# A change to a kernel

A Trainium2 kernel in raw Bass. Each change is traced through the code before it is run; then its result is given, and at the end why.

## The inputs

From the reference program:

~~~python
kernel_name = 'mk_conv_seq_d2_conv_nchw256_r2_a24d8c'
~~~

The reference program's inputs, by name, type and shape:

~~~text
x: float32 [8, 128, 32, 32]
L0_conv_theta_w: float32 [128, 128]
L0_conv_theta_b: float32 [128]
L0_conv_phi_w: float32 [128, 128]
L0_conv_phi_b: float32 [128]
L0_conv_g_w: float32 [128, 128]
L0_conv_g_b: float32 [128]
L0_conv_wz_w: float32 [128, 128]
L0_conv_wz_b: float32 [128]
L0_conv_w: float32 []
L1_conv_Wq: float32 [16, 128]
L1_conv_bq: float32 [16]
L1_conv_Wk: float32 [16, 128]
L1_conv_bk: float32 [16]
L1_conv_Wv: float32 [128, 128]
L1_conv_bv: float32 [128]
L1_conv_gamma: float32 []
L1_conv_Wf: float32 [128, 256]
L1_conv_bf: float32 [128]
~~~

## The kernel

This version passes the check below.

~~~python
from contextlib import ExitStack
import concourse.bass as bass
from concourse import mybir
B, C, N, CK = 8, 128, 1024, 16
P = 128
HALF = N // 2
TPB = HALF // P
KT = N // P
CPB = 4
ROW = 32
KROWS = 3 * ROW
BLOCKS = []
for _i in range(B + 2):
    if _i < B:
        BLOCKS.append((0, _i, 0))
    _between = [(1, _i - 2, 1)] if 0 <= _i - 2 else []
    _second = [(0, _i, 1)] if _i < B else []
    BLOCKS += _second + _between if _i == B - 1 else _between + _second
    if 0 <= _i - 1 < B:
        BLOCKS.append((1, _i - 1, 0))
UNITS = TPB * len(BLOCKS)
PERIOD = 16
LOOP_FROM, LOOP_TRIPS = 20, 5
LOOP_TO = LOOP_FROM + PERIOD * LOOP_TRIPS
LAST_STEP = UNITS + 5
def block_index(layer, b, h):
    return BLOCKS.index((layer, b, h))
def _schedule():
    at = {k: ([], []) for k in range(LAST_STEP)}
    def put(k, when, *groups):
        at[k][when].extend(groups)
    for n in range(4):
        put(n, 1, ("g", 0, n))
    put(5, 0, ("theta", 1, 0))
    put(5, 1, ("theta", 1, 1))
    put(6, 1, ("phi", 1, 0))
    put(7, 0, ("phi", 1, 1))
    put(8, 0, ("y", 0, 0))
    put(8, 1, ("g", 1, 0))
    put(9, 1, ("g", 1, 1))
    put(10, 0, ("z", 0, 0))
    put(10, 1, ("g", 1, 2))
    put(11, 0, ("setup", 0, 0))
    put(11, 1, ("g", 1, 3))
    put(12, 0, ("y", 0, 1))
    put(12, 1, ("qk", 0, 0))
    put(13, 1, ("z", 0, 1))
    put(14, 1, ("qk", 0, 1))
    put(15, 1, ("f", 0, 0))
    put(16, 0, ("theta", 2, 0))
    put(16, 1, ("v", 0, 0))
    put(17, 0, ("theta", 2, 1))
    put(17, 1, ("v", 0, 1))
    put(18, 0, ("phi", 2, 0))
    put(18, 1, ("v", 0, 2))
    put(19, 0, ("phi", 2, 1))
    put(19, 1, ("v", 0, 3))
    for i in range(2, B):
        k = LOOP_FROM + PERIOD * (i - 2)
        put(k, 0, ("y", i - 1, 0))
        put(k, 1, ("f", i - 2, 1))
        put(k + 1, 0, ("g", i, 0))
        put(k + 1, 1, ("z", i - 1, 0))
        put(k + 2, 0, ("g", i, 1))
        put(k + 2, 1, ("y", i - 1, 1))
        put(k + 3, 0, ("g", i, 2))
        put(k + 3, 1, ("g", i, 3))
        put(k + 4, 1, ("z", i - 1, 1))
        put(k + 5, 0, ("r", i - 2, 0))
        if i == B - 1:
            continue
        put(k + 6, 1, ("f", i - 1, 0))
        put(k + 7, 1, ("qk", i - 1, 0))
        put(k + 9, 1, ("qk", i - 1, 1))
        put(k + 11, 0, ("theta", i + 1, 0))
        put(k + 11, 1, ("r", i - 2, 1))
        put(k + 12, 0, ("theta", i + 1, 1))
        put(k + 13, 0, ("phi", i + 1, 0))
        put(k + 14, 0, ("phi", i + 1, 1))
        put(k + 8, 1, ("v", i - 1, 0))
        put(k + 10, 1, ("v", i - 1, 1))
        put(k + 14, 1, ("v", i - 1, 2))
        put(k + 15, 1, ("v", i - 1, 3))
    t = LOOP_FROM + PERIOD * (B - 3)
    put(t + 6, 1, ("f", B - 2, 0))
    put(t + 7, 1, ("qk", B - 2, 0))
    put(t + 9, 1, ("qk", B - 2, 1))
    put(t + 10, 1, ("y", B - 1, 0))
    put(t + 11, 0, ("v", B - 2, 0))
    put(t + 11, 1, ("v", B - 2, 1))
    put(t + 12, 0, ("z", B - 1, 0))
    put(t + 12, 1, ("v", B - 2, 2))
    put(t + 13, 0, ("f", B - 2, 1))
    put(t + 13, 1, ("v", B - 2, 3))
    put(t + 14, 1, ("y", B - 1, 1))
    put(t + 15, 1, ("r", B - 3, 1))
    put(t + 16, 0, ("z", B - 1, 1))
    put(t + 16, 1, ("qk", B - 1, 0))
    put(t + 17, 1, ("f", B - 1, 0))
    put(t + 18, 1, ("qk", B - 1, 1))
    put(t + 19, 1, ("r", B - 2, 0))
    for n in range(4):
        put(t + 20 + n, 1, ("v", B - 1, n))
    put(t + 23, 1, ("r", B - 2, 1))
    put(t + 24, 1, ("f", B - 1, 1))
    put(t + 27, 1, ("r", B - 1, 0))
    put(t + 30, 1, ("r", B - 1, 1))
    return at
SCHEDULE = _schedule()
ORDER = {}
for _k in range(LAST_STEP):
    for _g in SCHEDULE[_k][0] + SCHEDULE[_k][1]:
        ORDER[_g] = len(ORDER)
LOOP_GROUPS = sum(len(SCHEDULE[k][0] + SCHEDULE[k][1]) for k in range(LOOP_FROM))
GROUPS_PER_PERIOD = sum(len(SCHEDULE[k][0] + SCHEDULE[k][1]) for k in range(LOOP_FROM, LOOP_FROM + PERIOD))
HURRIED = {0: (6, 6, 7, 7), 1: (10, 10, 11, 11), 30: (126, 126, 127, 127), 31: (128, 128, 130, 131)}
VALUE_STEPS = [HURRIED.get(gb, tuple(TPB * gb + 6 + c for c in range(CPB))) for gb in range(len(BLOCKS))]
SPLIT_V = {k: (b, n // 2) for k in range(LAST_STEP) for kind, b, n in SCHEDULE[k][0] + SCHEDULE[k][1]
           if kind == "v" and n % 2 == 1 and not (n == 1 and LOOP_FROM <= k < LOOP_TO)}
SPLIT_V.update({LOOP_FROM + PERIOD * i + 14: (i + 1, 0) for i in range(LOOP_TRIPS)})
SPLIT_X = {3: 1, 14: 2, **{LOOP_FROM + PERIOD * (i - 2) + 9: i + 1 for i in range(2, B - 1)}}
KEEP_X = {0: 0, 5: 1, **{LOOP_FROM + PERIOD * (i - 2) + 5: i for i in range(2, B)}}
LOAD_X = {0: 1, 6: 2, **{LOOP_FROM + PERIOD * (i - 2) + 7: i + 1 for i in range(2, B - 1)}}
WARM_UP = 9
W_THETA, W_PHI, W_G, W_Z, W_F2, W_F1, W_V, W_Q = range(0, 8 * P, P)
W_K = W_Q + CK
W_COLS = 7 * P + 2 * CK
SPLIT_COLS = 5 * P
def build(nc, x, weights_t, columns, qk_bias, g_bias, gates, out):
    f32, f32r = mybir.dt.float32, mybir.dt.float32r
    ALU, ACT, AX = mybir.AluOpType, mybir.ActivationFunctionType, mybir.AxisListType
    with ExitStack() as ctx:
        def sb(name, shape, dt=f32):
            return ctx.enter_context(nc.sbuf_tensor(name, shape, dt))
        def sem(name):
            return ctx.enter_context(nc.semaphore(name))
        w_all = sb("w_all", [P, W_COLS])
        w_parts = sb("w_parts", [P, 2, SPLIT_COLS], f32r)
        w_hi, w_lo = w_parts[:, 0, :], w_parts[:, 1, :]
        wqk = sb("wqk", [P, 4, ROW])
        wqk_hi = sb("wqk_hi", [P, P], f32r)
        wqk_lo = sb("wqk_lo", [P, P], f32r)
        wv = sb("wv", [P, P])
        wv_parts = sb("wv_parts", [P, 2, P], f32r)
        f_bias = sb("f_bias", [P, 1])
        g_bias_rows = sb("g_bias_rows", [P, P])
        col = sb("col", [P, 5])
        qk_b = sb("qk_b", [P, 2])
        gate = sb("gate", [P, 2])
        keep = sb("keep", [P, 2])
        ident = sb("ident", [P, P])
        ones = sb("ones", [P, P])
        ones_r = sb("ones_r", [P, P], f32r)
        zero = sb("zero", [P, 1])
        warm = sb("warm", [P, 1])
        x_raw = sb("x_raw", [P, N])
        x_hi = sb("x_hi", [P, N], f32r)
        x_lo = sb("x_lo", [P, N], f32r)
        x_keep_0 = sb("x_keep_0", [P, N])
        x_keep = sb("x_keep", [P, N])
        theta_hi = sb("theta_hi", [P, N], f32r)
        theta_lo = sb("theta_lo", [P, N], f32r)
        phi_hi = sb("phi_hi", [P, N], f32r)
        phi_lo = sb("phi_lo", [P, N], f32r)
        proj_full = sb("proj_full", [P, 2, HALF])
        values_full = sb("values_full", [P, N])
        g_hi = sb("g_hi", [P, N], f32r)
        g_lo = sb("g_lo", [P, N], f32r)
        v_hi = sb("v_hi", [P, N], f32r)
        v_lo = sb("v_lo", [P, N], f32r)
        q_op = sb("q_op", [KROWS, N], f32r)
        k_op = sb("k_op", [KROWS, N], f32r)
        probs = sb("probs", [P, 2, N])
        pt_hi = sb("pt_hi", [P, 2, KT, HALF], f32r)
        pt_lo = sb("pt_lo", [P, 2, KT, HALF], f32r)
        neg_max = sb("neg_max", [P, 4])
        row_sum = sb("row_sum", [P, 4, TPB])
        r_inv = sb("r_inv", [P, 4, TPB])
        r_hi = sb("r_hi", [P, TPB], f32r)
        r_lo = sb("r_lo", [P, TPB])
        diag_hi = sb("diag_hi", [P, HALF], f32r)
        diag_lo = sb("diag_lo", [P, HALF], f32r)
        r_rows = sb("r_rows", [P, HALF])
        ut = sb("ut", [P, 2, HALF])
        y_full = sb("y_full", [P, HALF])
        y_hi = sb("y_hi", [P, HALF], f32r)
        y_lo = sb("y_lo", [P, HALF], f32r)
        z_full = sb("z_full", [P, HALF])
        z_hi = sb("z_hi", [P, N], f32r)
        z_lo = sb("z_lo", [P, N], f32r)
        f_part = sb("f_part", [P, N])
        o_sb = sb("o_sb", [P, N])
        g_hi_0 = sb("g_hi_0", [P, N], f32r)
        g_lo_0 = sb("g_lo_0", [P, N], f32r)
        def theta_of(b):
            return (v_hi, v_lo) if b == 0 else (theta_hi, theta_lo)
        def phi_of(b):
            return (z_hi, z_lo) if b == 0 else (phi_hi, phi_lo)
        def g_of(b):
            return (g_hi_0, g_lo_0) if b == 0 else (g_hi, g_lo)
        def q_of(b):
            return {B - 2: theta_lo, B - 1: theta_hi}.get(b, q_op)
        def k_of(b):
            return {B - 2: phi_lo, B - 1: phi_hi}.get(b, k_op)
        def v_of(b):
            return {B - 2: (x_hi, x_lo), B - 1: (g_hi, g_lo)}.get(b, (v_hi, v_lo))
        def f_of(b):
            return x_keep_0 if b == B - 2 else f_part
        scores = ctx.enter_context(nc.psum_tensor("scores", [P, 2, N], f32))
        trans = ctx.enter_context(nc.psum_tensor("trans", [P, N], f32))
        accum = ctx.enter_context(nc.psum_tensor("accum", [P, HALF], f32))
        misc = ctx.enter_context(nc.psum_tensor("misc", [P, HALF], f32))
        weights_loaded = sem("weights_loaded")
        rest_loaded = sem("rest_loaded")
        small_loaded = sem("small_loaded")
        x_loaded = sem("x_loaded")
        ident_ready = sem("ident_ready")
        consts_ready = sem("consts_ready")
        zero_ready = sem("zero_ready")
        w_split = sem("w_split")
        rest_split = sem("rest_split")
        wqk_made = sem("wqk_made")
        wqk_split = sem("wqk_split")
        setup_done = sem("setup_done")
        wv_split = sem("wv_split")
        x_split = sem("x_split")
        x_kept = sem("x_kept")
        scores_ready = sem("scores_ready")
        max_ready = sem("max_ready")
        probs_ready = sem("probs_ready")
        trans_ready = sem("trans_ready")
        pt_hi_ready = sem("pt_hi_ready")
        pt_lo_ready = sem("pt_lo_ready")
        pv_done = sem("pv_done")
        accum_drained = sem("accum_drained")
        r_inv_ready = sem("r_inv_ready")
        misc_ready = sem("misc_ready")
        misc_drained = sem("misc_drained")
        qk_hi_ready = sem("qk_hi_ready")
        k_copied = sem("k_copied")
        q_lo_ready = sem("q_lo_ready")
        proj_split = sem("proj_split")
        first_ready = sem("first_ready")
        first_hi = sem("first_hi")
        x_first = [sem("x_first_0"), sem("x_first_1")]
        x_first_hi = sem("x_first_hi")
        r_split = sem("r_split")
        keep_made = sem("keep_made")
        diag_ready = sem("diag_ready")
        g_biased = sem("g_biased")
        v_copied = sem("v_copied")
        g_split = sem("g_split")
        v_split = sem("v_split")
        y_split = sem("y_split")
        z_split = sem("z_split")
        out_ready = sem("out_ready")
        stored = [sem("stored_0"), sem("stored_1")]
        def units(k, it):
            return k + 1 + PERIOD * it
        def banks(k, bank, it):
            return 2 * k + bank + 1 + 2 * PERIOD * it
        def blocks(gb, it):
            return gb + 1 + (PERIOD // TPB) * it
        def chunks(gb, c, it):
            return CPB * gb + c + 1 + PERIOD * it
        def groups(group, it):
            n = ORDER[group]
            if not isinstance(it, int) and n < LOOP_GROUPS:
                kind, b, h = group
                n = max(n, ORDER[kind, b + 1, h] - GROUPS_PER_PERIOD)
            return n + 1 + GROUPS_PER_PERIOD * it
        def halves(b, h, it, each=1):
            return each * (2 * b + h + 1) + 2 * each * it
        def projection(kind, b, h, it):
            return 8 * b + 4 * (kind == "phi") + 2 * h + 2 + 8 * it
        def out_count(gb, it):
            return sum(1 for n in range(gb + 1) if BLOCKS[n][0] == 1) + 2 * it
        def cols(h):
            return slice(h * HALF, (h + 1) * HALF)
        def f(ap):
            return ap.bitcast(f32)
        def steps(engine, emit):
            for k in range(LOOP_FROM):
                emit(k, 0)
            with engine.Fori(0, LOOP_TRIPS) as it:
                for k in range(LOOP_FROM, LOOP_FROM + PERIOD):
                    emit(k, it)
            for k in range(LOOP_TO, LAST_STEP):
                emit(k, 0)
        def slot(gb):
            layer, _, h = BLOCKS[gb]
            return 2 * layer + h
        def last_of_slot(gb):
            layer, b, h = BLOCKS[gb]
            return block_index(layer, b - 1, h) if b else gb - PERIOD // TPB
        def result_of(gb):
            return scores[:, 0, 0:HALF] if gb == len(BLOCKS) - 1 else accum[:, :]
        def drained_block(k):
            ended = [gb for gb in range(len(BLOCKS)) if VALUE_STEPS[gb][-1] == k - 1]
            return ended[0] if ended else None
        def quarter_free(engine, kind, b, h, it):
            if kind == "g" and b == 1:
                engine.wait_ge(g_split, halves(0, h, it, 2))
            elif kind == "g" and b > 1:
                engine.wait_ge(v_split, halves(b - 2, h, it, 2))
            elif kind == "v" and b < B - 1:
                engine.wait_ge(g_split, halves(b + 1, h, it, 2))
            elif kind == "v":
                engine.wait_ge(v_split, halves(b - 1, h, it, 2))
        def value_quarter(quarter):
            full = values_full[:, :].rearrange("p (q n c) -> p q n c", q=4, n=2)
            main, cross = (misc[:, :].rearrange("p (n s c) -> p n s c", n=2, s=2)[:, :, s, :] for s in (0, 1))
            return full[:, quarter, :, :], main, cross
        def summed_block(k):
            gb, off = divmod(k - 5, TPB)
            return gb if off == 0 and 0 <= gb < len(BLOCKS) else None
        block = ctx.enter_context(nc.Block())
        @block.sync
        def _(sp):
            for h in range(2):
                sp.dma_start(x_raw[:, cols(h)], x[0, :, cols(h)]).then_inc(x_first[h], 16)
            sp.dma_start(col[:, :], columns).then_inc(small_loaded, 16)
            sp.dma_start(qk_b[:, :], qk_bias).then_inc(small_loaded, 16)
            sp.dma_start(gate[:, :], gates.partition_broadcast(P)).then_inc(small_loaded, 16)
            sp.dma_start(g_bias_rows[:, :], g_bias.partition_broadcast(P)).then_inc(small_loaded, 16)
            sp.dma_start(w_all[:, 2 * P:W_COLS], weights_t[:, 2 * P:W_COLS]).then_inc(rest_loaded, 16)
            def emit(k, it):
                if k in LOAD_X:
                    b = LOAD_X[k]
                    sp.wait_ge(x_kept, b + it)
                    sp.dma_start(x_raw[:, :], x[b + it]).then_inc(x_loaded, 16)
                gb = drained_block(k)
                if gb is not None and BLOCKS[gb][0] == 1:
                    _, b, h = BLOCKS[gb]
                    sp.wait_ge(out_ready, out_count(gb, it))
                    sp.dma_start(out[b + it, :, cols(h)], o_sb[:, cols(h)]).then_inc(stored[h], 16)
            steps(sp, emit)
            for h in range(2):
                sp.wait_ge(stored[h], 16 * B)
        @block.tensor
        def _(pe):
            def three(dst, hi_l, lo_l, hi_r, lo_r):
                nc.tensor.matmul(dst, hi_l, hi_r, start=True, stop=False)
                nc.tensor.matmul(dst, hi_l, lo_r, start=False, stop=False)
                return nc.tensor.matmul(dst, lo_l, hi_r, start=False, stop=True)
            def unit_scores(k, it):
                layer, b, h = BLOCKS[k // TPB]
                t = k % TPB
                if k >= 2:
                    pe.wait_ge(probs_ready, units(k - 2, it))
                if k == 0:
                    pe.wait_ge(proj_split, 6)
                elif t == 0 and layer == 0:
                    pe.wait_ge(proj_split, projection("phi", b, 1, it))
                if t == 0 and layer == 1:
                    pe.wait_ge(misc_drained, groups(("qk", b, 1), it))
                    pe.wait_ge(k_copied, halves(b, 1, it))
                for half in range(2):
                    if k == 0 and half == 1:
                        pe.wait_ge(proj_split, 8)
                    dst = scores[:, k % 2, cols(half)]
                    if layer == 0:
                        queries = slice(TPB * h + t, N, KT)
                        (t_hi, t_lo), (p_hi, p_lo) = theta_of(b), phi_of(b)
                        last = three(dst, t_hi[:, queries], t_lo[:, queries], p_hi[:, cols(half)], p_lo[:, cols(half)])
                    else:
                        q0 = h * HALF + t * P
                        last = nc.tensor.matmul(dst, q_of(b)[0:KROWS, q0:q0 + P], k_of(b)[0:KROWS, cols(half)],
                                                start=True, stop=True)
                last.then_inc(scores_ready, 1)
            def unit_transposes(k, it):
                pe.wait_ge(probs_ready, units(k, it))
                for bank in range(2):
                    if k >= 1:
                        pe.wait_ge(pt_lo_ready, banks(k - 1, bank, it))
                    for n in range(4 * bank, 4 * bank + 4):
                        last = nc.tensor.transpose(trans[:, n * P:(n + 1) * P], probs[:, k % 2, n * P:(n + 1) * P],
                                                   ident[:, :])
                    last.then_inc(trans_ready, 1)
            def value_chunk(gb, c, it):
                layer, b, h = BLOCKS[gb]
                hi, lo = g_of(b) if layer == 0 else v_of(b)
                last_block = gb == len(BLOCKS) - 1
                if c == 0:
                    if not last_block:
                        pe.wait_ge(pt_lo_ready, banks(TPB * gb + TPB - 1, 1, it))
                    pe.wait_ge(g_split if layer == 0 else v_split, halves(b, 1, it, 2))
                    if gb and not last_block:
                        pe.wait_ge(accum_drained, blocks(gb - 1, it))
                tiles, queries = range(2 * c, 2 * c + 2), slice(0, HALF)
                if last_block:
                    pair, part = divmod(c, 2)
                    pe.wait_ge(pt_lo_ready, banks(TPB * gb + 2 * pair + 1, part, it))
                    tiles, queries = range(4 * part, 4 * part + 4), slice(pair * 2 * P, (pair + 1) * 2 * P)
                dst = result_of(gb)[:, queries]
                for n in tiles:
                    tile = slice(n * P, (n + 1) * P)
                    p_hi, p_lo = pt_hi[:, gb % 2, n, queries], pt_lo[:, gb % 2, n, queries]
                    nc.tensor.matmul(dst, hi[:, tile], p_hi, start=(n == 0), stop=False)
                    nc.tensor.matmul(dst, hi[:, tile], p_lo, start=False, stop=False)
                    last = nc.tensor.matmul(dst, lo[:, tile], p_hi, start=False, stop=(n == KT - 1))
                last.then_inc(pv_done, 1)
            def small(group, it):
                kind, b, h = group
                if ORDER[group]:
                    pe.wait_ge(misc_drained, ORDER[group] + GROUPS_PER_PERIOD * it)
                if kind in ("theta", "phi"):
                    w0 = W_THETA if kind == "theta" else W_PHI
                    pe.wait_ge(x_split, 2 * (b + 1) + 2 * it)
                    last = three(misc[:, :], w_hi[:, w0:w0 + P], w_lo[:, w0:w0 + P], x_hi[:, cols(h)], x_lo[:, cols(h)])
                elif kind in ("g", "v"):
                    if kind == "g":
                        pe.wait_ge(x_split, 2 * (b + 1) + 2 * it)
                        m_hi, m_lo, w = x_hi, x_lo, w_parts[:, :, W_G:W_G + P]
                    else:
                        pe.wait_ge(z_split, halves(b, h // 2, it, 2))
                        m_hi, m_lo, w = z_hi, z_lo, wv_parts[:, :, :]
                    for n in range(2):
                        tile = slice((2 * h + n) * P, (2 * h + n + 1) * P)
                        c0 = 2 * n * P
                        nc.tensor.matmul(misc[:, c0:c0 + 2 * P], m_hi[:, tile], w, start=True, stop=False)
                        last = nc.tensor.matmul(misc[:, c0:c0 + P], m_lo[:, tile], w[:, 0, :], start=False, stop=True)
                elif kind == "y":
                    pe.wait_ge(accum_drained, blocks(block_index(0, b, h), it))
                    for n in range(4):
                        last = nc.tensor.transpose(misc[:, n * P:(n + 1) * P], ut[:, h, n * P:(n + 1) * P], ident[:, :])
                elif kind == "z":
                    pe.wait_ge(y_split, halves(b, h, it, 2))
                    last = three(misc[:, :], w_hi[:, W_Z:W_Z + P], w_lo[:, W_Z:W_Z + P], y_hi[:, :], y_lo[:, :])
                elif kind == "qk":
                    pe.wait_ge(z_split, halves(b, h, it, 2))
                    last = three(misc[:, :], wqk_hi[:, :], wqk_lo[:, :], z_hi[:, cols(h)], z_lo[:, cols(h)])
                elif kind == "f":
                    last = three(misc[:, :], w_hi[:, W_F2:W_F2 + P], w_lo[:, W_F2:W_F2 + P],
                                 z_hi[:, cols(h)], z_lo[:, cols(h)])
                elif kind == "r":
                    pe.wait_ge(diag_ready, 2 * out_count(block_index(1, b, h), it))
                    nc.tensor.matmul(misc[:, :], ones_r[:, :], diag_hi[:, :], start=True, stop=False)
                    last = nc.tensor.matmul(misc[:, :], ones_r[:, :], diag_lo[:, :], start=False, stop=True)
                else:
                    pe.wait_ge(consts_ready, 3)
                    nc.tensor.matmul(misc[:, 0:P], w_all[:, W_V:W_V + P], w_all[:, W_F1:W_F1 + P], start=True, stop=True)
                    last = nc.tensor.matmul(misc[:, P:P + 1], w_all[:, W_F1:W_F1 + P], col[:, 3:4],
                                            start=True, stop=True)
                last.then_inc(misc_ready, 1)
            pe.wait_ge(consts_ready, 2)
            for _ in range(WARM_UP):
                nc.tensor.matmul(misc[:, :], ones_r[:, :], ones_r[:, :].unsqueeze(1).broadcast_to([P, 4, P]),
                                 start=True, stop=True)
            pe.wait_ge(w_split, 2)
            for h in range(2):
                pe.wait_ge(x_split, h + 1)
                for i, w0 in enumerate((W_THETA, W_PHI)):
                    three(scores[:, i, cols(h)], w_hi[:, w0:w0 + P], w_lo[:, w0:w0 + P],
                          x_hi[:, cols(h)], x_lo[:, cols(h)]).then_inc(first_ready, 1)
            def emit(k, it):
                if 0 <= k < UNITS:
                    unit_scores(k, it)
                if k == 0:
                    pe.wait_ge(rest_split, 2)
                    pe.wait_ge(ident_ready, 2)
                if k == 12:
                    pe.wait_ge(wqk_split, 2)
                if k == 16:
                    pe.wait_ge(wv_split, 2)
                before, after = SCHEDULE[k]
                for group in before:
                    small(group, it)
                for gb in range(len(BLOCKS)):
                    for c in range(CPB):
                        if VALUE_STEPS[gb][c] == k:
                            value_chunk(gb, c, it)
                for group in after:
                    small(group, it)
                if 0 <= k - 1 < UNITS:
                    unit_transposes(k - 1, it)
            steps(pe, emit)
        @block.scalar
        def _(act):
            act.dma_start(w_all[:, 0:2 * P], weights_t[:, 0:2 * P]).then_inc(weights_loaded, 16)
            act.wait_ge(consts_ready, 1)
            nc.scalar.activation(warm[:, :], ones[:, 0:1], ACT.Exp)
            for h in range(2):
                act.wait_ge(x_first[h], 16)
                nc.scalar.activation(x_hi[:, cols(h)], x_raw[:, cols(h)], ACT.Copy).then_inc(x_first_hi, 1)
            act.wait_ge(small_loaded, 64)
            for n, (h, i) in enumerate(((0, 0), (0, 1), (1, 0), (1, 1))):
                act.wait_ge(first_ready, n + 1)
                hi, _ = theta_of(0) if i == 0 else phi_of(0)
                nc.scalar.activation(hi[:, cols(h)], scores[:, i, cols(h)], ACT.Identity,
                                     bias=col[:, i:i + 1]).then_inc(first_hi, 1)
            def unit_exp(k, it):
                gb, t = divmod(k, TPB)
                act.wait_ge(max_ready, units(k, it))
                if k >= 2:
                    act.wait_ge(trans_ready, banks(k - 2, 1, it))
                if t == 0 and gb >= 5:
                    act.wait_ge(r_inv_ready, blocks(last_of_slot(gb), it))
                nc.scalar.activation(probs[:, k % 2, :], scores[:, k % 2, :], ACT.Exp, bias=neg_max[:, k % 4:k % 4 + 1],
                                     accum_out=row_sum[:, slot(gb), t:t + 1]).then_inc(probs_ready, 1)
            def unit_hi(k, it):
                gb, t = divmod(k, TPB)
                for bank in range(2):
                    act.wait_ge(trans_ready, banks(k, bank, it))
                    if t == 0 and bank == 0 and gb >= 2:
                        act.wait_ge(pv_done, chunks(gb - 2, CPB - 1, it))
                    nc.scalar.activation(pt_hi[:, gb % 2, 4 * bank:4 * bank + 4, t * P:(t + 1) * P],
                                         trans[:, cols(bank)].rearrange("p (n q) -> p n q", n=4),
                                         ACT.Copy).then_inc(pt_hi_ready, 1)
            def small(group, it):
                kind, b, h = group
                if kind not in ("theta", "phi", "v", "qk", "f", "r"):
                    return
                act.wait_ge(misc_ready, groups(group, it))
                if kind == "v":
                    quarter, main, _ = value_quarter(h)
                    if h % 2 == 0:
                        quarter_free(act, kind, b, h // 2, it)
                    nc.scalar.activation(quarter, main, ACT.Copy).then_inc(v_copied, 1)
                    return
                if kind in ("theta", "phi"):
                    c = 0 if kind == "theta" else 1
                    if projection(kind, b, h, 0) > 4:
                        act.wait_ge(proj_split, projection(kind, b, h, it) - 4)
                    nc.scalar.activation(proj_full[:, h, :], misc[:, :], ACT.Identity,
                                         bias=col[:, c:c + 1]).then_inc(misc_drained, 1)
                elif kind == "qk":
                    q, k = q_of(b), k_of(b)
                    nc.scalar.activation(q[0:KROWS, cols(h)], misc[0:KROWS, :], ACT.Identity,
                                         bias=qk_b[0:KROWS, 0:1]).then_inc(qk_hi_ready, 1)
                    nc.scalar.activation(k[0:ROW, cols(h)], misc[KROWS:P, :], ACT.Identity,
                                         bias=qk_b[KROWS:P, 0:1]).then_inc(qk_hi_ready, 1)
                elif kind == "f":
                    if b > 0 and b != B - 2:
                        last = (1, b - 2 if b == B - 1 else b - 1, h)
                        act.wait_ge(out_ready, out_count(block_index(*last), it))
                    if (b, h) == (0, 0):
                        act.wait_ge(setup_done, 1)
                    nc.scalar.activation(f_of(b)[:, cols(h)], misc[:, :], ACT.Identity,
                                         bias=f_bias[:, :]).then_inc(misc_drained, 1)
                else:
                    nc.scalar.activation(r_rows[:, :], misc[:, :], ACT.Copy).then_inc(misc_drained, 1)
            def keep_x(b, it):
                act.wait_ge(x_split, 2 * b + 2 + 2 * it)
                if b >= 2:
                    act.wait_ge(misc_drained, groups(("z", b - 1, 1), it))
                dst = x_keep_0 if b == 0 else x_keep
                nc.scalar.activation(dst[:, :], x_raw[:, :], ACT.Identity, scale=keep[:, 0:1],
                                     bias=keep[:, 1:2]).then_inc(x_kept, 1)
            def emit(k, it):
                gb = drained_block(k)
                if gb is not None and BLOCKS[gb][0] == 0:
                    _, b, h = BLOCKS[gb]
                    act.wait_ge(pv_done, chunks(gb, CPB - 1, it))
                    if b > 0:
                        act.wait_ge(misc_ready, groups(("y", b - 1, h), it))
                    nc.scalar.activation(ut[:, h, :], accum[:, :], ACT.Copy).then_inc(accum_drained, 1)
                if 0 <= k - 2 < UNITS:
                    unit_hi(k - 2, it)
                if 0 <= k - 1 < UNITS:
                    unit_exp(k - 1, it)
                for group in SCHEDULE[k][0] + SCHEDULE[k][1]:
                    small(group, it)
                if k in KEEP_X:
                    if k == 0:
                        act.wait_ge(keep_made, 2)
                    keep_x(KEEP_X[k], it)
            steps(act, emit)
        @block.vector
        def _(dve):
            nc.vector.memset(ones[:, :], 1.0).then_inc(consts_ready, 1)
            nc.vector.memset(ones_r[:, :].bitcast(f32), 1.0).then_inc(consts_ready, 1)
            nc.vector.memset(wqk[:, :, :], 0.0).then_inc(wqk_made, 1)
            dve.wait_ge(weights_loaded, 16)
            nc.vector.tensor_copy(w_hi[:, 0:2 * P], w_all[:, 0:2 * P]).then_inc(w_split, 1)
            dve.wait_ge(w_split, 1)
            nc.vector.tensor_tensor(w_lo[:, 0:2 * P], w_all[:, 0:2 * P], f(w_hi[:, 0:2 * P]),
                                    ALU.subtract).then_inc(w_split, 1)
            for h in range(2):
                dve.wait_ge(x_first_hi, h + 1)
                nc.vector.tensor_tensor(x_lo[:, cols(h)], x_raw[:, cols(h)], f(x_hi[:, cols(h)]),
                                        ALU.subtract).then_inc(x_split, 1)
            dve.wait_ge(small_loaded, 64)
            for n, (h, i) in enumerate(((0, 0), (0, 1), (1, 0), (1, 1))):
                dve.wait_ge(first_hi, n + 1)
                hi, lo = theta_of(0) if i == 0 else phi_of(0)
                nc.vector.scalar_tensor_tensor(lo[:, cols(h)], scores[:, i, cols(h)], col[:, i:i + 1], f(hi[:, cols(h)]),
                                               ALU.add, ALU.subtract).then_inc(proj_split, 2)
            def late_setup():
                dve.wait_ge(rest_loaded, 16)
                dve.wait_ge(consts_ready, 2)
                nc.vector.tensor_scalar(qk_b[0:KROWS, 0:1], qk_b[0:KROWS, 0:1], CK ** -0.5, None, ALU.mult).then_inc(consts_ready, 1)
                dve.wait_ge(wqk_made, 1)
                for n in range(4):
                    w0, scale = (W_Q, CK ** -0.5) if n < 3 else (W_K, 1.0)
                    nc.vector.tensor_scalar(wqk[:, n, 0:CK], w_all[:, w0:w0 + CK], scale, None,
                                            ALU.mult).then_inc(wqk_made, 1)
                dve.wait_ge(wqk_made, 5)
                flat = wqk[:, :, :].rearrange("p n c -> p (n c)")
                nc.vector.tensor_copy(wqk_hi[:, :], flat).then_inc(wqk_split, 1)
                dve.wait_ge(wqk_split, 1)
                nc.vector.tensor_tensor(wqk_lo[:, :], flat, f(wqk_hi[:, :]), ALU.subtract).then_inc(wqk_split, 1)
            def unit_max(k, it):
                dve.wait_ge(scores_ready, units(k, it))
                if k >= 4:
                    dve.wait_ge(probs_ready, units(k - 4, it))
                nc.vector.tensor_reduce(neg_max[:, k % 4:k % 4 + 1], scores[:, k % 2, :], AX.X, ALU.max,
                                        negate=True).then_inc(max_ready, 1)
            def unit_lo(k, it):
                gb, t = divmod(k, TPB)
                for bank in range(2):
                    dve.wait_ge(pt_hi_ready, banks(k, bank, it))
                    if t == 0 and bank == 0 and gb >= 2:
                        dve.wait_ge(pv_done, chunks(gb - 2, CPB - 1, it))
                    at = (slice(None), gb % 2, slice(4 * bank, 4 * bank + 4), slice(t * P, (t + 1) * P))
                    nc.vector.tensor_tensor(pt_lo[at], trans[:, cols(bank)].rearrange("p (n q) -> p n q", n=4),
                                            f(pt_hi[at]), ALU.subtract).then_inc(pt_lo_ready, 1)
            def small(group, it):
                kind, b, h = group
                if kind in ("theta", "phi", "f", "r"):
                    return
                if kind == "qk":
                    q, k = q_of(b), k_of(b)
                    two, three = slice(ROW, 2 * ROW), slice(2 * ROW, 3 * ROW)
                    dve.wait_ge(qk_hi_ready, halves(b, h, it, 2) - 1)
                    nc.vector.scalar_tensor_tensor(q[two, cols(h)], misc[two, :], qk_b[two, 0:1], f(q[two, cols(h)]),
                                                   ALU.add, ALU.subtract).then_inc(q_lo_ready, 1)
                    dve.wait_ge(qk_hi_ready, halves(b, h, it, 2))
                    nc.vector.scalar_tensor_tensor(k[three, cols(h)], misc[KROWS:P, :], qk_b[0:ROW, 1:2],
                                                   f(k[0:ROW, cols(h)]), ALU.add, ALU.subtract).then_inc(misc_drained, 1)
                    nc.vector.tensor_copy(k[two, cols(h)], f(k[0:ROW, cols(h)])).then_inc(k_copied, 1)
                    return
                dve.wait_ge(misc_ready, groups(group, it))
                four = misc[:, :].rearrange("p (n c) -> p n c", n=4)
                if kind in ("g", "v"):
                    quarter, main, cross = value_quarter(h)
                    if kind == "g":
                        if h % 2 == 0:
                            quarter_free(dve, kind, b, h // 2, it)
                        nc.vector.tensor_tensor(quarter, main, g_bias_rows[:, :].unsqueeze(1).broadcast_to([P, 2, P]),
                                                ALU.add).then_inc(g_biased, 1)
                        dve.wait_ge(g_biased, 4 * b + h + 1 + 4 * it)
                    else:
                        dve.wait_ge(v_copied, 4 * b + h + 1 + 4 * it)
                    nc.vector.tensor_tensor(quarter, cross, quarter, ALU.add).then_inc(misc_drained, 1)
                elif kind == "y":
                    if 2 * b + h:
                        dve.wait_ge(y_split, halves(b, h, it, 2) - 2)
                    gb = block_index(0, b, h)
                    dve.wait_ge(r_inv_ready, blocks(gb, it))
                    nc.vector.tensor_tensor(y_full[:, :].rearrange("p (n c) -> p n c", n=4), four,
                                            r_inv[:, slot(gb), :].unsqueeze(2).broadcast_to([P, 4, P]),
                                            ALU.mult).then_inc(misc_drained, 1)
                elif kind == "z":
                    if 2 * b + h:
                        dve.wait_ge(z_split, halves(b, h, it, 2) - 2)
                    dve.wait_ge(x_kept, b + 1 + it)
                    keep_of = x_keep_0 if b == 0 else x_keep
                    nc.vector.scalar_tensor_tensor(z_full[:, :], misc[:, :], gate[:, 0:1], keep_of[:, cols(h)],
                                                   ALU.mult, ALU.add).then_inc(misc_drained, 1)
                else:
                    nc.vector.scalar_tensor_tensor(f_bias[:, :], misc[:, P:P + 1], gate[:, 1:2], col[:, 4:5],
                                                   ALU.mult, ALU.add).then_inc(setup_done, 1)
                    nc.vector.tensor_scalar(wv[:, :], misc[:, 0:P], gate[:, 1:2], None,
                                            ALU.mult).then_inc(misc_drained, 1)
                    dve.wait_ge(misc_drained, groups(group, it))
                    nc.vector.tensor_copy(wv_parts[:, 0, :], wv[:, :]).then_inc(wv_split, 1)
                    dve.wait_ge(wv_split, 1)
                    nc.vector.tensor_tensor(wv_parts[:, 1, :], wv[:, :], f(wv_parts[:, 0, :]), ALU.subtract).then_inc(wv_split, 1)
            def emit(k, it):
                gb = drained_block(k)
                if gb is not None and BLOCKS[gb][0] == 1:
                    _, b, h = BLOCKS[gb]
                    dve.wait_ge(pv_done, chunks(gb, CPB - 1, it))
                    dve.wait_ge(misc_drained, groups(("r", b, h), it))
                    if b > 0:
                        dve.wait_ge(stored[h], 16 * b + 16 * it)
                    nc.vector.tensor_tensor(o_sb[:, cols(h)], result_of(gb), r_rows[:, :],
                                            ALU.mult).then_inc(accum_drained, 1)
                    dve.wait_ge(accum_drained, blocks(gb, it))
                    dve.wait_ge(misc_drained, groups(("f", b, h), it))
                    nc.vector.tensor_tensor(o_sb[:, cols(h)], o_sb[:, cols(h)], f_of(b)[:, cols(h)],
                                            ALU.add).then_inc(out_ready, 1)
                gb = summed_block(k)
                if gb is not None:
                    dve.wait_ge(probs_ready, units(TPB * gb + TPB - 1, it))
                    nc.vector.reciprocal(r_inv[:, slot(gb), :], row_sum[:, slot(gb), :]).then_inc(r_inv_ready, 1)
                if 0 <= k - 2 < UNITS:
                    unit_lo(k - 2, it)
                if k == 2:
                    late_setup()
                before, after = SCHEDULE[k]
                for group in before:
                    small(group, it)
                if 0 <= k < UNITS:
                    unit_max(k, it)
                for group in after:
                    small(group, it)
            steps(dve, emit)
        @block.gpsimd
        def _(pool):
            nc.gpsimd.memset(zero[:, :], 0.0).then_inc(zero_ready, 1)
            nc.gpsimd.memset(ident[:, :], 0.0).then_inc(ident_ready, 1)
            pool.wait_ge(zero_ready, 1)
            def round_to(hi, full):
                return nc.gpsimd.tensor_tensor(hi, full, zero[:, :].broadcast_to([P, full.shape[1]]), ALU.add)
            def split_x(b, it):
                pool.wait_ge(x_loaded, 16 * b + 16 * it)
                pool.wait_ge(misc_ready, groups(("g", b - 1, 3), it))
                round_to(x_hi[:, :], x_raw[:, :]).then_inc(x_split, 1)
                pool.wait_ge(x_split, 2 * b + 1 + 2 * it)
                nc.gpsimd.tensor_tensor(x_lo[:, :], x_raw[:, :], f(x_hi[:, :]), ALU.subtract).then_inc(x_split, 1)
            def parts(full, hi, lo, done, count):
                round_to(hi, full).then_inc(done, 1)
                pool.wait_ge(done, count - 1)
                nc.gpsimd.tensor_tensor(lo, full, f(hi), ALU.subtract).then_inc(done, 1)
            def small(group, it):
                kind, b, h = group
                if kind not in ("theta", "phi", "g", "y", "z"):
                    return
                if kind == "g":
                    if h % 2 == 0:
                        return
                    h = h // 2
                pool.wait_ge(misc_drained, groups(group, it))
                if kind in ("theta", "phi"):
                    hi, lo = (theta_hi, theta_lo) if kind == "theta" else (phi_hi, phi_lo)
                    parts(proj_full[:, h, :], hi[:, cols(h)], lo[:, cols(h)], proj_split, projection(kind, b, h, it))
                    return
                if kind == "g":
                    if b > 1:
                        pool.wait_ge(pv_done, chunks(block_index(0, b - 1, 1), CPB - 1, it))
                    hi, lo = g_of(b)
                    parts(values_full[:, cols(h)], hi[:, cols(h)], lo[:, cols(h)], g_split, halves(b, h, it, 2))
                elif kind == "y":
                    if 2 * b + h:
                        last = ("z", b, 0) if h else ("z", b - 1, 1)
                        pool.wait_ge(misc_ready, groups(last, it))
                    parts(y_full[:, :], y_hi[:, :], y_lo[:, :], y_split, halves(b, h, it, 2))
                else:
                    if b > 0:
                        readers = [(kind, b - 1, h) for kind in ("qk", "f")] + [("v", b - 1, 2 * h + 1)]
                        last = max(readers, key=ORDER.get)
                        pool.wait_ge(misc_ready, groups(last, it))
                    parts(z_full[:, :], z_hi[:, cols(h)], z_lo[:, cols(h)], z_split, halves(b, h, it, 2))
            def split_v(b, h, it):
                pool.wait_ge(misc_drained, groups(("v", b, 2 * h + 1), it))
                if b > 0 and b != B - 2:
                    last = (0, b, 1) if b == B - 1 else (1, b - 1, 1)
                    pool.wait_ge(pv_done, chunks(block_index(*last), CPB - 1, it))
                hi, lo = v_of(b)
                parts(values_full[:, cols(h)], hi[:, cols(h)], lo[:, cols(h)], v_split, halves(b, h, it, 2))
            def emit(k, it):
                if k in SPLIT_X:
                    split_x(SPLIT_X[k], it)
                gb = summed_block(k - 1)
                if gb is not None and BLOCKS[gb][0] == 1:
                    _, b, h = BLOCKS[gb]
                    n = out_count(gb, 0)
                    pool.wait_ge(r_inv_ready, blocks(gb, it))
                    if n > 1 or not isinstance(it, int):
                        last = ORDER["r", b, 0] if h else ORDER["r", b - 1, 1] if b else ORDER["r", b, 1] - GROUPS_PER_PERIOD
                        pool.wait_ge(misc_ready, last + 1 + GROUPS_PER_PERIOD * it)
                    round_to(r_hi[:, :], r_inv[:, slot(gb), :]).then_inc(r_split, 1)
                    pool.wait_ge(r_split, 2 * n - 1 + 4 * it)
                    nc.gpsimd.tensor_tensor(r_lo[:, :], r_inv[:, slot(gb), :], f(r_hi[:, :]), ALU.subtract).then_inc(r_split, 1)
                    pool.wait_ge(r_split, 2 * n + 4 * it)
                    eye = ident[:, :].unsqueeze(1).broadcast_to([P, TPB, P])
                    for diag, r in ((diag_hi, f(r_hi[:, :])), (diag_lo, r_lo[:, :])):
                        nc.gpsimd.tensor_tensor(diag[:, :].rearrange("p (n q) -> p n q", n=TPB), eye,
                                                r.unsqueeze(2).broadcast_to([P, TPB, P]), ALU.mult).then_inc(diag_ready, 1)
                for group in SCHEDULE[k][0] + SCHEDULE[k][1]:
                    small(group, it)
                if k in SPLIT_V:
                    split_v(*SPLIT_V[k], it)
            pool.wait_ge(ident_ready, 1)
            nc.gpsimd.affine_select(out=ident[:, :], in_=ident[:, :], compare_op=ALU.not_equal, fill=1.0, base=0,
                                    pattern=[[-1, P]], channel_multiplier=1).then_inc(ident_ready, 1)
            rest = slice(2 * P, SPLIT_COLS)
            pool.wait_ge(rest_loaded, 16)
            nc.gpsimd.tensor_copy(w_hi[:, rest], w_all[:, rest]).then_inc(rest_split, 1)
            pool.wait_ge(rest_split, 1)
            nc.gpsimd.tensor_tensor(w_lo[:, rest], w_all[:, rest], f(w_hi[:, rest]), ALU.subtract).then_inc(rest_split, 1)
            pool.wait_ge(small_loaded, 64)
            nc.gpsimd.tensor_scalar(keep[:, 0:1], gate[:, 0:1], -1.0, 1.0, ALU.mult, ALU.add).then_inc(keep_made, 1)
            nc.gpsimd.tensor_tensor(keep[:, 1:2], gate[:, 0:1], col[:, 2:3], ALU.mult).then_inc(keep_made, 1)
            steps(pool, emit)
def kernel(x, L0_conv_theta_w, L0_conv_theta_b, L0_conv_phi_w, L0_conv_phi_b, L0_conv_g_w, L0_conv_g_b,
           L0_conv_wz_w, L0_conv_wz_b, L0_conv_w, L1_conv_Wq, L1_conv_bq, L1_conv_Wk, L1_conv_bk, L1_conv_Wv,
           L1_conv_bv, L1_conv_gamma, L1_conv_Wf, L1_conv_bf):
    import numpy as np
    import concourse.bacc as bacc
    from concourse.bass_utils import run_bass_kernel_spmd
    def a(v):
        return np.asarray(v)
    f1, f2 = a(L1_conv_Wf)[:, :C], a(L1_conv_Wf)[:, C:]
    qk = np.zeros((P, 2), np.float32)
    for n in range(4):
        qk[ROW * n:ROW * n + CK, 0] = a(L1_conv_bq) if n < 3 else a(L1_conv_bk)
    qk[0:CK, 1] = a(L1_conv_bk)
    arrays = {
        "x": np.ascontiguousarray(a(x).reshape(B, C, N)),
        "weights_t": np.ascontiguousarray(np.concatenate(
            [a(L0_conv_theta_w).T, a(L0_conv_phi_w).T, a(L0_conv_g_w).T, a(L0_conv_wz_w).T, f2.T, f1.T,
             a(L1_conv_Wv), a(L1_conv_Wq).T, a(L1_conv_Wk).T], axis=1)),
        "columns": np.ascontiguousarray(np.stack(
            [a(L0_conv_theta_b), a(L0_conv_phi_b), a(L0_conv_wz_b), a(L1_conv_bv), a(L1_conv_bf)], axis=1)),
        "qk_bias": qk,
        "g_bias": np.ascontiguousarray(a(L0_conv_g_b)),
        "gates": np.stack([a(L0_conv_w), a(L1_conv_gamma)]),
    }
    nc = bacc.Bacc("TRN2", target_bir_lowering=False, num_devices=1)
    args = [nc.dram_tensor(f"{name}_dram", v.shape, mybir.dt.from_np(v.dtype), kind="ExternalInput").ap()
            for name, v in arrays.items()]
    out = nc.dram_tensor("out_dram", (B, C, N), mybir.dt.float32, kind="ExternalOutput").ap()
    build(nc, *args, out)
    r = run_bass_kernel_spmd(nc, [{f"{name}_dram": v for name, v in arrays.items()}], core_ids=[0])
    return r.results[0]["out_dram"].reshape(B, C, 32, 32)
~~~

## The check

Each version is built for the chip and then run in the instruction-level simulator with its race detector on. The run must end, and the outputs must be finite and agree with the reference within bounds. A version can fail by a data race, a semaphore race, a deadlock, NaN or inf, wrong values, a read of memory that it has not written, or a refusal by the build. The simulator fills memory that was never written with NaN and refuses most reads of bytes that still belong to an earlier tile. The race detector takes semaphore waits and drains, with what follows from them, as order. Queue order serves between TensorE's matmuls and transposes, except in the row-tile case below; on another engine it does not order a compute instruction's write after an earlier compute instruction's read, whatever the distance. It also counts as data races, when nothing orders them, two engines on one PSUM bank and 32-partition quadrant, reads included; two matmuls from different row tiles of one tiling mode into one bank and quadrant; and two Pool instructions in which different Q7 cores both read or both write the same 16 partitions, the cores being counted from each operand's start partition. A wait on an engine's compute instruction covers its earlier compute instructions. Most reads of SBUF or PSUM bytes last written under another tensor's name are refused, padding included.

## Change 1, to the kernel above

~~~diff
--- before.py
+++ after.py
@@ -677,10 +677,11 @@
                         dve.wait_ge(stored[h], 16 * b + 16 * it)
                     nc.vector.tensor_tensor(o_sb[:, cols(h)], result_of(gb), r_rows[:, :],
                                             ALU.mult).then_inc(accum_drained, 1)
-                    dve.wait_ge(accum_drained, blocks(gb, it))
-                    dve.wait_ge(misc_drained, groups(("f", b, h), it))
-                    nc.vector.tensor_tensor(o_sb[:, cols(h)], o_sb[:, cols(h)], f_of(b)[:, cols(h)],
-                                            ALU.add).then_inc(out_ready, 1)
+                    if gb == len(BLOCKS) - 1:
+                        dve.wait_ge(accum_drained, blocks(gb, it))
+                        dve.wait_ge(misc_drained, groups(("f", b, h), it))
+                        nc.vector.tensor_tensor(o_sb[:, cols(h)], o_sb[:, cols(h)], f_of(b)[:, cols(h)],
+                                                ALU.add).then_inc(out_ready, 1)
                 gb = summed_block(k)
                 if gb is not None:
                     dve.wait_ge(probs_ready, units(TPB * gb + TPB - 1, it))
@@ -771,6 +772,13 @@
                                                 r.unsqueeze(2).broadcast_to([P, TPB, P]), ALU.mult).then_inc(diag_ready, 1)
                 for group in SCHEDULE[k][0] + SCHEDULE[k][1]:
                     small(group, it)
+                gb = drained_block(k)
+                if gb is not None and BLOCKS[gb][0] == 1 and gb < len(BLOCKS) - 1:
+                    _, b, h = BLOCKS[gb]
+                    pool.wait_ge(accum_drained, blocks(gb, it))
+                    pool.wait_ge(misc_drained, groups(("f", b, h), it))
+                    nc.gpsimd.tensor_tensor(o_sb[:, cols(h)], o_sb[:, cols(h)], f_of(b)[:, cols(h)],
+                                            ALU.add).then_inc(out_ready, 1)
                 if k in SPLIT_V:
                     split_v(*SPLIT_V[k], it)
             pool.wait_ge(ident_ready, 1)
~~~

### Trace

1. The diff, hunk by hunk.
 - Vector `emit`: the second `o_sb[:, cols(h)]` operation (adding `f_of(b)`), its waits on `accum_drained` and `misc_drained`, and its `out_ready` increment stay only for `gb == len(BLOCKS) - 1`. The multiply by `r_rows` stays.
 - Pool `emit`: after the `small` loop and before `split_v`, the same add runs for the other layer-1 blocks, with the same two waits, incrementing `out_ready`. Touched: `o_sb`, `f_part` or `x_keep_0`, `accum_drained`, `misc_drained`, `out_ready`.

2. Legality. `o_sb`, `f_part` and `x_keep_0` are fp32 SBUF tensors of [P, N]; the slices are [128, 512]. The Trainium skill's PSUM page bars GpSimd from PSUM. `result_of(gb)` and its PSUM operand stay on the Vector engine, so the new operands are legal. Both operands start at partition 0, so each Q7 core stays in its own 16 partitions.

3. The block list by hand. gb 0,1 = (0,0,0),(0,0,1); 2,3,4 = (0,1,0),(0,1,1),(1,0,0). For i = 2..6: 4i-3 = (0,i,0), 4i-2 = (1,i-2,1), 4i-1 = (0,i,1), 4i = (1,i-1,0). Then 25..28 = (0,7,0),(0,7,1),(1,5,1),(1,6,0), and 29..31 = (1,6,1),(1,7,0),(1,7,1). `drained_block` gives step 4gb+10 normally, so gb 4 drains at 26, gb 6 at 34, gb 8 at 42, which is 26 in the next trip. gb 30 drains at 128, gb 31 at 132.

4. Does the `o_sb` handoff hold? The Pool add for gb 6 waits `accum_drained` ≥ 7, which the Vector multiply raises. The store waits `out_ready` ≥ 2, raised by the add. The next multiply into that half waits `stored[1]` ≥ 16 at step 50. Read and write of `o_sb` are closed in both directions.

5. Can `out_ready` be met by the wrong increment? Pool gives 1 to 15, Vector gives 16. The last Vector block waits `misc_drained` for ("r", 7, 1). That PE group waits `diag_ready` ≥ 32, made in Pool step 130, after the Pool add at step 128. A wait on an engine's compute instruction covers its earlier compute instructions, so increment 15 precedes 16. No semaphore race here. On `accum_drained`, ACT and Vector increments remain chained by `value_chunk`'s wait, and 31 and 32 are both from Vector.

6. Can Pool block for ever? At step 26 ACT's ("f", 1, 0) waits `out_ready` ≥ 1 for gb 4. Pool reaches that add in step 26 after `small`, and step 26 has only the f group, which Pool skips. The add needs f(0,0) from step 15 and the Vector multiply of step 26. At step 34 Pool does ("phi", 3, 1) first, which needs an ACT drain only, then the add for gb 6, which needs f(0,1) of step 20. In the tail, gb 27 (step 118), gb 28 (122) and gb 29 (126) need r groups at 115, 119 and 123, whose diagonals come from Pool steps 114, 118 and 122. No cycle appears.

7. Who protects `f_part` from being overwritten while Pool still reads it? The writer is ACT:
 `if b > 0 and b != B - 2:` ... `act.wait_ge(out_ready, ...)`.
 For half 0 in the loop, the code is emitted from ("f", 1, 0), so b = 1 and the wait is present: trip 0 waits 1, trip 1 waits 3. Half 0 closes.

8. Half 1 in the loop: `put(k, 1, ("f", i - 2, 1))` with i = 2 puts ("f", 0, 1) at step 20. The loop body is emitted once from steps 20..35, so b is the Python value 0 for all five trips. `b > 0` is false, and no `out_ready` wait is emitted. `f_of(0)` is `f_part`. On trip 0 this is the first write of half 1. On trip 1 (logical step 36) it overwrites `f_part[:, 512:1024]` with f(1,1), whose predecessor f(0,1) is read by the add for gb 6, (1,0,1), at step 34.

9. What ordered the two before? The add was a Vector instruction in step 34. At step 36 the group ("y", 2, 0) is drained by Vector, later on the same queue, and ("f", 1, 1) on PE waits that `misc_drained` value. A wait on Vector's y drain covers the earlier add, and ACT's f waits `misc_ready` from PE. The chain ran entirely through the Vector queue.

10. Does any chain from Pool replace it? The add now sits on Pool in step 34, after ("phi", 3, 1) and before `split_v(1, 0)`. Candidates before ACT's f of step 36:
 - PE `unit_scores(36)`, block 9 = (0,3,0): waits `proj_split` for phi(3,1). Those Pool instructions precede the add, so the add is not covered.
 - PE value chunks at 34..36 belong to gb 7 (0,2,1): they wait `g_split` for image 2, made by Pool at step 23.
 - `v_split` for v(1,0) and v(1,1), raised by Pool after the add, is first awaited by gb 8's chunk 0 at step 38.
 - Pool's next diagonals, for gb 8, are also step 38; `split_x` is at offset 9, steps 29 and 45.
 - Vector's y(2,0) waits the `y_split` of y(1,1), Pool step 22.
 - ACT's v(1,2) at step 34 waits `g_split` of image 2; v(1,3) waits nothing from Pool; the `unit_exp` and `unit_hi` waits concern Vector and PE.
 - ACT waits on `out_ready` last at step 26, value 1; the gb 6 add gives 2. The store's semaphore is awaited by Vector at step 50.
 None comes after the add, so the chain is open.

11. Follow it: Pool reads `f_part[:, 512:1024]` for (1,0,1) while ACT may write the same bytes for f(1,1), with neither direction ordered. The same hole opens at every later trip, steps 52, 68, 84. At step 100, outside the loop, the group is ("f", 5, 1), b = 5, with its wait present. f(6,·) uses `x_keep_0`, and f(7,·) waits for (1,5,h), so the tail closes.

12. Forecast: handoff, counts and progress hold. The exposed access is Pool's read of half 1 of `f_part` against ACT's write in the next trip, unordered on every schedule from logical step 36. A race report should come before wrong values matter, since it depends on missing order, not on timing.

Verdict before the run: it fails with a data race (chance of passing: 4 in 100).

### Result

The version failed with a data race.

~~~text
RaceCondition: Single-core race (core 0)
WRITE(f_part) without proper synchronization with prior op READ(f_part) which is Pool instruction #84, but this WRITE is only synchronized with Pool instructions through #83.
Prior Instruction I-4322 :  PL TensorTensor wait:S[misc_drained]>=R[Pool_tmp_4250] out=[dt.float32@o_sb_set+512:[[1024, 128], [1, 512]]] in=[dt.float32@o_sb_set+512:[[1024, 128], [1, 512]], dt.float32@f_part_set+512:[[1024, 128], [1, 512]]] op=AluOpType.add  update:S[out_ready]++1
Current Instruction I-2515 : ACT Activation wait:S[misc_ready]>=R[Activation_tmp_2512] out=[dt.float32@f_part_set+512:[[1024, 128], [1, 512]]] in=[dt.float32@misc_set:[[512, 128], [1, 512]], dt.float32@f_bias_set:[[1, 128], [1, 1]], 1, 0] func=ActivationFunctionType.Identity  update:S[misc_drained]++1
~~~

## Trying a fix

Steps 8 to 11 found this. Pool #84, I-4322, reads `f_part` half 1 and raises `out_ready`; ACT's write, I-2515, is covered only through #83. The `("f", 0, 1)` group in the loop needs its own wait, `out_ready` at `2 * it`.

~~~diff
--- before.py
+++ after.py
@@ -535,4 +535,6 @@
                         last = (1, b - 2 if b == B - 1 else b - 1, h)
                         act.wait_ge(out_ready, out_count(block_index(*last), it))
+                    elif b == 0 and not isinstance(it, int):
+                        act.wait_ge(out_ready, 2 * it)
                     if (b, h) == (0, 0):
                         act.wait_ge(setup_done, 1)
~~~

Block (1, it - 1, 1) is output number 2 * it, so later trips wait for exactly the add that read half 1. Trip 0 waits for 0, which is always met; its uncounted increments follow ACT's drain of gb 3. The awaited add lies two steps earlier and needs nothing from ACT's later steps, so no cycle forms. The remaining risks are a register wait of zero and a tail race hidden so far. Chance of passing: 87 in 100.

The patched version passed the check.

The run confirms that the register wait at `2 * it`, zero on trip 0, passes and that no tail race was hidden; it says nothing of a chip, where the patched version was not run. The patch cures the fault and keeps every moved add on Pool. It gives up only ACT's freedom to refill half 1 ahead of that add. A wait of `2 + 2 * it` in ACT's v(1, 3) group, one step earlier, would likely serve too, untested.

## Why change 1 failed

The deciding rule is the check's: a write on another engine needs a semaphore wait or a drain, or what follows from one, that comes after the earlier read. Before the change, Vector's y(2,0) drain, queued behind the add, supplied it through `misc_drained`, PE's f group and `misc_ready`.

The Trainium skill's architecture overview says that engines run in parallel and that unsynchronized access is a real hazard, so a chip could give wrong values; not run.

The trace in hindsight. The forecast was right, by the right cause: steps 8 to 10 decided it.

Step 4 is false: "The next multiply into that half waits `stored[1]` ≥ 16 at step 50". Step 50 is trip 1 of the code traced for gb 6, where b = 0, so `if b > 0` emits no `stored` wait.

Step 10 repeats it: "The store's semaphore is awaited by Vector at step 50" has the same error. Likely the later x load on the same Sync queue, awaited through `x_loaded` by Pool at step 45, gives the order there: within one ring a later packet's write comes after an earlier packet's read. The passing kernel has the same lines.

Step 10 also errs in "is first awaited by gb 8's chunk 0 at step 38". Vector's g(3,0) at step 37 calls `quarter_free`, which awaits `v_split` ≥ 6, the value that `split_v(1, 0)` gives. That is still after the f group of step 36, so the conclusion stands.

The patched version's pass also bears out step 11 for the tail: the waits printed there needed no change.

To carry over. When a read moves to another engine, find every later overwrite of that buffer and check that its wait still covers the new reader. In a loop body traced once, evaluate guards such as `b > 0` with the traced value, not the logical trip's.
